# A change to a kernel

A Trainium2 kernel in raw Bass. Each change is traced through the code before it is run; then its result is given, and at the end why.

## The inputs

The reference program's inputs, by name, type and shape:

~~~text
x: float32 [3125, 128]
src: int32 [53125]
dst: int32 [53125]
edge_type_64: int32 [53125]
L0_gnn_W_self: float32 [128, 128]
L0_gnn_b_self: float32 [128]
L0_gnn_W_msg: float32 [128, 128]
L0_gnn_b_msg: float32 [128]
L0_gnn_rel_emb: float32 [64, 128]
L1_gnn_W1_l: float32 [128, 128]
L1_gnn_W1_r: float32 [128, 128]
L1_gnn_b1: float32 [128]
L1_gnn_W2_l: float32 [128, 128]
L1_gnn_W2_r: float32 [128, 128]
L1_gnn_b2: float32 [128]
~~~

## The kernel

This version passes the check below. Parts that the changes do not touch are left out, as marked.

~~~python
from contextlib import ExitStack
import math
import numpy as np
import concourse.bass as bass
from concourse import mybir
ALU = mybir.AluOpType
ACT = mybir.ActivationFunctionType
AX = mybir.AxisListType
F32 = mybir.dt.float32
F16 = mybir.dt.float16
I32 = mybir.dt.int32
P = 128
N = 3125
D = 128
E = 53125
RELATIONS = 64
REL_ROW = P - RELATIONS
GROUP = 4
PAIR = 2
PAIRS = GROUP // PAIR
TILES = 416
GROUPS = TILES // GROUP
FULL_TILES = E // P
REST = E - FULL_TILES * P
SLOTS = 3
RING = 2
BLOCKS = (N + P - 1) // P
# ... lines 28 to 31 left out
TILE_C = BLOCKS * TILE_W
# ... lines 33 to 37 left out
CHUNK = 512
CHUNKS = (N + CHUNK - 1) // CHUNK
LAST = N - CHUNK * (CHUNKS - 1)
SUB = CHUNK // P
EVEN = [(SUB * c, SUB) for c in range(CHUNKS - 1)] + [(BLOCKS - 1, 1)]
ENDING = EVEN[:-2] + [EVEN[-1], (BLOCKS - 1 - SUB, SUB - 1), (BLOCKS - 2, 1)]
PLAN = [(layer, *chunk) for layer, chunks in enumerate((EVEN, EVEN, ENDING)) for chunk in chunks]
ALL_CHUNKS = len(PLAN)
SPLIT = 2048.0
SCALE = 256.0
LOADED = 2
NEXT = 4
TYPE_AT, LOW_AT, M_AT = 0, P, 2 * P
HOT_C = M_AT + TILE_C
PLACED, FROM_BASE = range(2)
PIECE, PIECES = 64, 3
assert RELATIONS == PIECE and REL_ROW + PIECES * PIECE == M_AT
THIRD_SLOT = 14
PART = 256
MARGIN = 22
EARLY_PARTS = 11
# ... lines 59 to 65 stand in the diff
LOW_FROM = 10
LOW_LATE = 3
def low_piece(block):
    return next(k for k, (first, end) in enumerate(LOW_PIECES) if first <= block < end)
def products_of(part):
    if part:
        return [(b, which) for b in range(BLOCKS) for which in range(2)]
    return [(b, 0) for b in range(BLOCKS)] + [
        (b, 1) for first, end in LOW_PIECES for b in range(first, end)]
def spread():
# ... lines 76 to 82 stand in the diff
            for t in some:
                tiles[k][t] = group
        first, count = at, 0
        if part < EARLY_PARTS and group > READY[part]:
            count = min(max(room, 0), 2 * BLOCKS - at)
        products.append((part, first, first + count))
        at += count
        if at == 2 * BLOCKS:
            if part % 2:
                k = part // 2
# ... lines 93 to 95 left out
                else:
                    waiting += [(group + 2 + t, k, 6, (t,)) for t in range(SUB)]
            part, at = part + 1, 0
# ... lines 99 to 114 left out
def layer_of(q):
    return PLAN[q][0]
def chunk_of(q):
    return q - layer_of(q) * CHUNKS
def first_tile(q):
    return PLAN[q][1]
def tiles_of(q):
    return PLAN[q][2]
def nodes_of(q):
    return min(N, (first_tile(q) + tiles_of(q)) * P) - first_tile(q) * P
def short(q):
    return first_tile(q) == BLOCKS - 1
def hot_slot(group):
    return group % 2 if group < THIRD_SLOT else (group - THIRD_SLOT + 2) % SLOTS
def hot_before(group):
    return max((g for g in range(group) if hot_slot(g) == hot_slot(group)), default=-1)
def slot_of(q):
    return q % 2 if q >= EARLY else 0
def before(q):
# ... lines 134 to 141 stand in the diff
                w2_l, w2_r, b_self, b_msg, b1, b2, x1_dram, h_dram, out):
    with ExitStack() as ctx:
        def sb(name, shape, dtype=F32):
            return ctx.enter_context(nc.sbuf_tensor(name, shape, dtype))
        def sem(name):
            return ctx.enter_context(nc.semaphore(name))
        base_i = sb("base", [P, GROUPS], I32)
        place_i = sb("place", [P, GROUPS, GROUP], I32)
        A = sb("counts", [P, BLOCKS, WIDTH], F16)
        table0 = sb("table0", [P, BLOCKS, 2, D], F16)
        table1 = sb("table1", [P, BLOCKS, 2, D], F16)
        hot = sb("hot", [P, SLOTS - 1, PAIRS, HOT_C, PAIR], F16)
        iota = sb("iota", [P, TILE_C, PAIR], F16)
        iota_type = sb("iota_type", [P, PAIRS, TYPE_W, PAIR], F16)
        edge = sb("edges", [P, 2, TILES], F16)
        edge_row = sb("edge_rows", [P, TILES // PAIR, PIECES, PAIR], F16)
        next_node = sb("next_node", [P, GROUPS], F16)
        next_block = sb("next_block", [P, GROUPS], F16)
        next_hot = sb("next_hot", [P, 2, BLOCKS, NEXT], F16)
# ... lines 161 to 167 stand in the diff
        scaled_flat = sb("scaled", [P, CHUNK])
        new_first = sb("new_first", [P, CHUNK])
        degree = sb("degree", [P, BLOCKS])
        rdeg = sb("rdeg", [P, BLOCKS])
        stats = sb("stats", [P, SUB, 6])
        moments = sb("moments", [P, SUB, 2])
        small = sb("small", [P, 16])
        std, offset = small[:, 0:SUB], small[:, SUB:2 * SUB]
# ... lines 176 to 178 left out
        peaks = sb("peaks", [P, PEAKS])
        stage_x = table1[:].rearrange("p b s d -> p (b s d)").bitcast(F32).rearrange(
            "p (b d) -> p b d", d=D)
        whole = A[:].rearrange("p b w -> p (b w)")
        lists = whole.bitcast(I32).rearrange("p (b w) -> p b w", b=BLOCKS)
        src_i, dst_i, type_i, block_i, first_i, start_i, offset_i = (
            lists[:, block, WIDTH // 2 - TILES:WIDTH // 2] for block in range(7))
        third_at = EARLY * SUB - SUB
        third_hot = table1[:, third_at:BLOCKS].rearrange("p b s d -> p (b s d)")[
            :, 0:PAIRS * HOT_C * PAIR].rearrange("p (h c t) -> p h c t", h=PAIRS, t=PAIR)
        hot_slots = (hot[:, 0], hot[:, 1], third_hot)
        later = hot[:].rearrange("p s h c t -> p (s h c t)").bitcast(F32)
        weights_later = later[:, 0:4 * D].rearrange("p (k d) -> p k d", d=D)
        sum_second = later[:, 4 * D:4 * D + CHUNK]
        new_second = later[:, 4 * D + CHUNK:4 * D + 2 * CHUNK]
# ... lines 194 to 201 stand in the diff
        over = stats[:].rearrange("p t s -> p (t s)")[:, 0:PEAKS]
        def by_tile(buffer):
            return buffer.rearrange("p (g t) -> p g t", t=GROUP)
        def sum_T(q):
            return (sum_first[:], sum_second)[slot_of(q)]
        def x_T(q):
# ... lines 208 to 213 stand in the diff
        def rows(buffer, q):
            return buffer[0:LAST, 0, :] if short(q) else buffer[:, 0:tiles_of(q), :]
        def weight(layer, which):
            return weights_first[:, which, :] if layer == 0 else weights_later[
                :, 2 * (layer - 1) + which, :]
        def table_in(q):
            return (table0, table1, table0)[layer_of(q)]
        def table_out(q):
            return (table1, table0)[layer_of(q)]
        def table_rows(table, q, part):
            first = first_tile(q)
            if short(q):
                return table[part * REL_ROW:part * REL_ROW + LAST, first, 0, :]
            return table[:, first:first + tiles_of(q), part, :]
        ps = ctx.enter_context(nc.psum_tensor("ps", [P, 8, 512], F32))
# ... lines 229 to 235 stand in the diff
            return (6, 2)[slot_of(q)]
        def window(group, half):
            count = HALVES[half].stop - HALVES[half].start
            return ps[:, 2 * (group % RING) + half, 0:count * GROUP_W].rearrange(
                "p (b w) -> p b w", w=GROUP_W)
        def relations(group):
            return ps[:, 2 * (group % RING) + 1, REL_C:REL_C + GROUP_W]
        def own_rows(q):
            return ps[:, OWN_BANKS[q % 3], :].rearrange("p (t d) -> p t d", d=D)
        def dense_rows(q):
            if short(q):
                return ps[0:LAST, dense_bank(q), 0:D]
            return ps[:, dense_bank(q), 0:tiles_of(q) * D].rearrange("p (t d) -> p t d", d=D)
# ... lines 249 to 253 left out
        weights_in = sem("weights_in")
        late_weights_in = sem("late_weights_in")
        stacked = sem("stacked")
        constants = sem("constants")
# ... lines 258 to 263 left out
        x_lo = sem("x_lo")
        weights_ready = sem("weights_ready")
# ... lines 266 to 268 left out
        copied = [sem(f"copied{k}") for k in range(2)]
        waited = sem("waited")
        agg_done = sem("agg_done")
# ... lines 272 to 281 stand in the diff
        preset_step = sem("preset_step")
        preset_done = sem("preset_done")
        dense_done = sem("dense_done")
# ... lines 285 to 291 left out
        lo_ready = sem("lo_ready")
# ... lines 293 to 335 left out
        G_DENSE = slice(P, P + D)
# ... lines 337 to 385 left out
        def general_sync(sp, found):
            def general():
                for to, given in ((g_src, src_t), (g_dst, dst_t), (g_type, type_t)):
                    sp.dma_start(to, given).then_inc(gs_edges, 16)
                for k, w in enumerate((w_msg, w_self, w1_l, w1_r, w2_l, w2_r)):
                    sp.dma_start(g_weights[:, k, :], w).then_inc(gs_edges, 16)
                sp.wait_ge(gs_setup, 3)
                for row, k, b in ((0, 0, b_self), (32, 0, b_msg), (0, 1, b1), (0, 2, b2)):
                    sp.dma_start(g_bias[row:row + 1, k, :], b).then_inc(gs_edges, 16)
                for layer, (source, sink) in enumerate(((x, x1_dram), (x1_dram, h_dram),
                                                        (h_dram, out))):
                    def step(tile, size, layer=layer, source=source, sink=sink):
# ... lines 398 to 400 left out
                        sp.dma_start(g_own[0:size], source[span, :]).then_inc(gs_own, 16)
# ... lines 402 to 404 left out
                        sp.dma_start(sink[span, :], g_new[0:size]).then_inc(gs_stored, 16)
                    node_tiles(sp, step)
                sp.wait_ge(gs_stored, 16 * 3 * BLOCKS)
            if_over(sp, found, general)
        def general_gpsimd(pool):
            def general():
# ... lines 411 to 423 left out
                for layer, source in enumerate((x, x1_dram, h_dram)):
                    hold(pool, gs_stored, 16 * BLOCKS * layer)
                    def step(tile, _, layer=layer, source=source):
# ... lines 427 to 444 left out
        def general_scalar(act):
            def general():
                for layer in range(3):
                    act.wait_ge(gs_pass, layer + 2)
                    def step(tile, size, layer=layer):
# ... lines 450 to 468 left out
        def general_tensor(pe):
            def general():
                pe.wait_ge(gs_setup, 7)
                pe.wait_ge(gs_edges, G_LOADS)
                for k in range(4):
                    hold(pe, gs_pass, k)
                    hold(pe, gs_row, BLOCKS * (k - 1))
                    def step(tile, first, k=k):
# ... lines 477 to 481 left out
                        for c in range(CHUNKS):
                            nodes = CHUNK if c < CHUNKS - 1 else LAST
                            last = nc.tensor.matmul(
# ... lines 485 to 487 left out
                        last.then_inc(gs_counted, 1)
# ... lines 489 to 492 left out
                    def dense(tile, size, layer=k - 1):
# ... lines 494 to 498 left out
                        to = ps[0:size, 7, G_DENSE]
# ... lines 500 to 509 left out
        def general_vector(dve):
            def general():
# ... lines 512 to 518 left out
                for k in range(4):
                    def step(tile, _, k=k):
# ... lines 521 to 541 left out
                    def rows_of(tile, size, layer=k - 1):
# ... lines 543 to 563 left out
                        nc.vector.tensor_scalar(y, y, g_moments[0:size, 0:1], g_std[0:size],
                                                ALU.subtract, ALU.mult).then_inc(gs_row, 1)
# ... lines 566 to 569 left out
        def _(sp):
            def load_turned(q):
                first = q * CHUNK
                sp.dma_start(x_T(q)[:, 0:nodes_of(q)], x_turned[:, first:first + nodes_of(q)]
                             ).then_inc(turned_in[q % 2], 16)
            def stack_counts(q):
                columns = slice(q * CHUNK, q * CHUNK + nodes_of(q))
                sp.wait_ge(agg_done, q + 1)
# ... lines 578 to 583 stand in the diff
            cut = BLOCKS // 2
            for half, span in enumerate((slice(0, cut), slice(cut, BLOCKS))):
                sp.dma_start(stage_x[:, span, :].rearrange("p b d -> p (b d)"),
                             x_rows[:, span.start * D:span.stop * D]).then_inc(x_in[half], 16)
            load_turned(0)
            for k, w in enumerate((w_msg, w_self)):
                sp.dma_start(weights_first[:, k, :], w).then_inc(weights_in, 16)
            for to, b in ((bias_first[:, 0, :], b_self), (bias_msg, b_msg),
                          (bias_first[:, 1, :], b1)):
                sp.dma_start(to, b.rearrange("o d -> (o d)").partition_broadcast(P)
                             ).then_inc(weights_in, 16)
            load_turned(1)
            for q in range(2, EARLY):
                sp.wait_ge(dense_done, q - 1)
# ... lines 598 to 600 left out
            sp.wait_ge(dense_done, EARLY)
            load_turned(EARLY)
            stack_counts(POSTED)
            wait_copied(sp, GROUPS)
            for k, w in enumerate((w1_l, w1_r, w2_l, w2_r)):
# ... lines 606 to 616 stand in the diff
                if not short(q):
                    to = to.rearrange("(t p) d -> p t d", p=P)
                sp.dma_start(to, rows(new(q), q)).then_inc(rows_stored[slot_of(q)], 16)
            found = load_flag(sp, mybir.EngineType.SP)
            for slot in range(2):
                sp.wait_ge(rows_stored[slot], stored_in(slot))
            general_sync(sp, found)
        @block.gpsimd
        def _(pool):
            nc.gpsimd.memset(most_type[:], float(RELATIONS - 1)).then_inc(constants, 1)
            nc.gpsimd.iota(iota[:], [[1, TILE_C], [0, PAIR]], base=0, channel_multiplier=0,
                           allow_small_or_imprecise_dtypes=True).then_inc(constants, 1)
            for t in range(GROUP):
                nc.gpsimd.iota(iota_type[:, t // PAIR, :, t % PAIR], [[1, TYPE_W]],
                               base=TYPE_COL[t], channel_multiplier=0,
                               allow_small_or_imprecise_dtypes=True).then_inc(constants, 1)
            nc.gpsimd.memset(ident, 0.0).then_inc(constants, 1)
            nc.gpsimd.memset(rel_ones[:], 0.0).then_inc(constants, 1)
            nc.gpsimd.memset(eps_col[:], EPS).then_inc(constants, 1)
            nc.gpsimd.memset(ones_col[:], 1.0).then_inc(constants, 1)
            nc.gpsimd.memset(degree[:], MOST_EDGES / 2).then_inc(constants, 1)
            nc.gpsimd.memset(peaks[:], 0.0).then_inc(constants, 1)
            pool.wait_ge(constants, 12)
            nc.gpsimd.affine_select(out=ident, in_=ident, compare_op=ALU.not_equal,
                                    fill=1.0, base=0, pattern=[[-1, P]],
                                    channel_multiplier=1).then_inc(constants, 1)
            pool.wait_ge(constants, 13)
            nc.gpsimd.memset(rel_ones[REL_ROW:P, :], 1.0).then_inc(constants, 1)
            general_gpsimd(pool)
        @block.scalar
        def _(act):
# ... lines 648 to 651 left out
            act.wait_ge(constants, 1)
# ... lines 653 to 658 left out
            def x_piece(piece):
# ... lines 660 to 663 left out
                nc.scalar.activation(table0[:, span, 0, :], stage_x[:, span], ACT.Copy,
                                     scale=SCALE).then_inc(x_hi, 1)
            def lead(q):
                nodes = nodes_of(q)
                act.wait_ge(agg_done, q + 1)
                if before(q) >= 0:
                    act.wait_ge(messages_done, before(q) + 1)
                if q == EARLY:
# ... lines 672 to 684 stand in the diff
                act.wait_ge(rdeg_ready, min(q, CHUNKS - 1) + 1)
                if q and layer_of(q - 1) == 1:
                    act.wait_ge(rows_ready, q)
# ... lines 688 to 700 stand in the diff
                if q:
                    act.wait_ge(rows_ready, q)
                nc.scalar.activation(std[0:part, 0:tiles_of(q)],
                                     moments[0:part, 0:tiles_of(q), 1],
                                     ACT.Sqrt, bias=eps_col[0:part]).then_inc(std_ready, 1)
# ... lines 706 to 709 left out
            def normalise(q, tiles):
                act.wait_ge(offset_ready, q + 1)
                for t in tiles:
                    last = nc.scalar.activation(new(q)[:, t], new(q)[:, t], ACT.Identity,
                                                bias=offset[:, t:t + 1], scale=std[:, t:t + 1])
                if t + 1 == SUB:
                    last.then_inc(rows_ready, 1)
            def high(q):
                act.wait_ge(rows_ready, q + 1)
                nc.scalar.activation(table_rows(table_out(q), q, 0), rows(new(q), q), ACT.Copy,
                                     scale=SCALE).then_inc(hi_ready, 1)
            act.wait_ge(base_ready, 1)
            for group in range(GROUPS):
# ... lines 723 to 727 left out
                for half in range(2):
                    act.wait_ge(counted[half], group + 1)
                    if group:
                        act.wait_ge(copied[half], group)
                    nc.scalar.copy(A[:, HALVES[half], bass.ds(bases[group % 8], GROUP_W)],
# ... lines 733 to 738 stand in the diff
                for k in range(EARLY):
                    behind = group - LAST_TILE[k]
                    if behind == 2:
                        scale(k)
                    elif behind == 8:
                        root(k)
                    elif 12 <= behind < 12 + SUB:
                        normalise(k, [behind - 12])
                    elif behind == 12 + SUB:
                        high(k)
            for q in range(EARLY, ALL_CHUNKS):
# ... lines 750 to 757 stand in the diff
                    gate(q - 1)
                else:
                    root(q - 1)
# ... lines 761 to 767 stand in the diff
            general_scalar(act)
        @block.tensor
        def _(pe):
# ... lines 771 to 776 left out
            def count(group, places):
# ... lines 778 to 785 left out
                def types(t):
                    column = slice(TYPE_COL[t], TYPE_COL[t] + TYPE_W)
                    return nc.tensor.matmul(
# ... lines 789 to 791 left out
                        skip_group_check=True)
# ... lines 793 to 800 left out
                for t in range(GROUP):
                    last = blocks(0, t)
                    if t + 1 < GROUP:
                        types(t)
                last.then_inc(counted[0], 1)
# ... lines 806 to 812 left out
                if not ends:
                    share(1)
                    nc.tensor.matmul(relations(then)[:, 0:1], row(tiles[-1], TYPE_AT, P),
                                     next_node[:, group:group + 1], start=False, stop=False,
                                     skip_group_check=True).then_inc(released, 1)
            def aggregate_part(part, first, end):
                q, at = part // 2, part % 2 * PART
                if first == 0 and end:
                    if part < EARLY_PARTS:
                        wait_copied(pe, READY[part])
# ... lines 823 to 826 left out
                for k in range(first, end):
                    b, which = products_of(part)[k]
                    if part == 0 and which:
                        pe.wait_ge(x_lo, low_piece(b) + 1)
                    last = nc.tensor.matmul(
# ... lines 832 to 834 left out
                if first < end == 2 * BLOCKS and at:
                    last.then_inc(agg_done, 1)
            def aggregate(q, blocks):
                table, nodes = table_in(q), nodes_of(q)
                at = first_tile(q) * P
                for b in blocks:
                    if q >= CHUNKS and chunk_of(q) == 0 and b % SUB == 0:
                        pe.wait_ge(lo_ready, (layer_of(q) - 1) * CHUNKS + b // SUB + 1)
                    if b == 0 and summed_before(q) >= 0:
                        pe.wait_ge(sum_ready, summed_before(q) + 1)
                    both = q >= CHUNKS and b + 1 == BLOCKS
                    if both and q == CHUNKS:
                        pe.wait_ge(stacked, 16 * CHUNKS)
                    for which in range(1 if both else 2):
                        last = nc.tensor.matmul(
                            ps[:, sums_bank(q), 0:nodes], table[:, b, which, :],
                            A[:, b, at:at + nodes], start=b == which == 0,
                            stop=b + 1 == BLOCKS and (both or which == 1),
# ... lines 853 to 875 stand in the diff
                if q == 0:
                    pe.wait_ge(own_stored, POSTED)
                for t in range(tiles_of(q)):
                    size, tile = min(P, nodes_of(q)), q * SUB + t
                    last = nc.tensor.matmul(
                        ps[0:size, DEG, tile:tile + 1],
                        A[:, BLOCKS - 1, tile * P:tile * P + size], rel_ones[:, 0:1],
                        start=True, stop=True)
                last.then_inc(deg_done, 1)
# ... lines 885 to 895 stand in the diff
                messages(q, tiles)
                if q >= POSTED:
                    own_later(q, tiles)
            def messages(q, tiles):
                layer, size = layer_of(q), min(P, nodes_of(q))
                if 0 in tiles:
                    pe.wait_ge(sum_ready, q + 1)
                    if q == 0:
                        pe.wait_ge(own_stored, POSTED)
# ... lines 905 to 911 stand in the diff
                        ps[0:size, messages_bank(q), t * D:(t + 1) * D], sum_T(q)[:, at],
                        weight(layer, 0), start=True, stop=True)
                if t + 1 == tiles_of(q):
                    sent.then_inc(messages_done, 1)
            def own_later(q, tiles):
                layer, size = layer_of(q), min(P, nodes_of(q))
                if 0 in tiles:
                    if q >= CHUNKS:
                        pe.wait_ge(own_ready, q - CHUNKS + 1)
                    else:
                        wait_turned(q)
                    if before(q) >= 0:
                        pe.wait_ge(y_ready, before(q) + 1)
                    pe.wait_ge(preset_done, q + 1 - POSTED)
                for t in tiles:
                    at = slice(t * P, t * P + size)
                    to = ps[0:size, dense_bank(q), t * D:(t + 1) * D]
                    last = nc.tensor.matmul(to, x_T(q)[:, at], weight(layer, 1), start=False,
                                            stop=False, skip_group_check=True)
                if t + 1 == tiles_of(q):
                    last.then_inc(dense_done, 1)
            def all_tiles(q):
                return range(tiles_of(q))
            def open_bank(bank):
                pe.wait_ge(constants, 2)
# ... lines 937 to 942 stand in the diff
                if group % LOADED == 0:
                    places = nc.values_load_multi_w_load_instructions(
# ... lines 945 to 949 left out
                if group in OWN:
                    own(OWN.index(group))
                for k in range(EARLY):
                    if group in TILE[k]:
                        dense(k, [t for t in range(SUB) if TILE[k][t] == group])
# ... lines 955 to 959 left out
            open_bank(dense_bank(EARLY))
# ... lines 961 to 965 left out
            for q in range(CHUNKS, ALL_CHUNKS):
                if not short(q):
# ... lines 968 to 974 stand in the diff
                        cut *= 2
# ... lines 976 to 982 stand in the diff
                    nc.tensor.matmul(ps[0:1, DEG, 0:1], any_over[:], ones_col[:],
                                     start=True, stop=True).then_inc(over_counted, 1)
            messages(ALL_CHUNKS - 1, all_tiles(ALL_CHUNKS - 1))
            general_tensor(pe)
        @block.vector
        def _(dve):
            nc.vector.memset(next_node[:, GROUPS - 1:GROUPS], 0.0)
            nc.vector.memset(next_block[:, GROUPS - 1:GROUPS], 0.0)
            for slot in range(SLOTS - 1):
                nc.vector.memset(hot_slots[slot][:, :, TYPE_AT:TYPE_AT + REL_ROW, :], 0.0)
            for bank in range(2 * RING):
                last = nc.vector.memset(ps[:, bank, :], 0.0)
            last.then_inc(cleared, 1)
# ... lines 996 to 1025 left out
            nc.vector.scalar_tensor_tensor(by_pair(1), in_pairs(block_i), -float(P), in_pairs(src_i),
                                           ALU.mult, ALU.add).then_inc(prep, 1)
            dve.wait_ge(prep, 6)
            nc.vector.scalar_tensor_tensor(edge[:, PLACED, :], block_i, float(TILE_W),
                                           offset_i, ALU.mult, ALU.add).then_inc(prep, 1)
# ... lines 1031 to 1039 left out
            dve.wait_ge(constants, 6)
            def one_hots(group):
                rows = hot_slots[hot_slot(group)]
                pairs = slice(group * PAIRS, (group + 1) * PAIRS)
                if group == THIRD_SLOT:
                    dve.wait_ge(x_lo, LOW_LATE)
# ... lines 1046 to 1064 left out
                nc.vector.tensor_tensor(
                    rows[:, :, TYPE_AT + REL_ROW:M_AT, :].rearrange(
                        "p h (k c) t -> p h k c t", c=PIECE),
                    iota[:, 0:PIECE, :].unsqueeze(1).unsqueeze(1).to_broadcast(
                        [P, PAIRS, PIECES, PIECE, PAIR]),
                    edge_row[:, pairs].unsqueeze(3).to_broadcast(
                        [P, PAIRS, PIECES, PIECE, PAIR]), ALU.is_equal)
                nc.vector.tensor_tensor(
                    rows[:, :, M_AT:M_AT + TILE_C, :],
                    iota[:].unsqueeze(1).to_broadcast([P, PAIRS, TILE_C, PAIR]),
                    edge[:, PLACED, group * GROUP:(group + 1) * GROUP].rearrange(
                        "p (h t) -> p h t", t=PAIR).unsqueeze(2).to_broadcast(
                        [P, PAIRS, TILE_C, PAIR]), ALU.is_equal).then_inc(v_hot, 1)
            def x_piece(piece):
                span = slice(*LOW_PIECES[piece])
                dve.wait_ge(x_hi, (span.stop - 1) // X_PIECE + 1)
# ... lines 1081 to 1099 stand in the diff
                dve.wait_ge(deg_done, k + 1)
                if k:
                    dve.wait_ge(deg_step, 2 * k)
                nc.vector.tensor_copy(degree[0:part, tiles], ps[0:part, DEG, tiles]
# ... lines 1104 to 1109 left out
            def preset(q):
                layer, size = layer_of(q), min(P, nodes_of(q))
                bias = bias_last[0:size] if layer == 2 else bias_first[0:size, layer, :]
                if q == 2 * CHUNKS:
                    dve.wait_ge(late_weights_in, 80)
                if not short(q):
                    bias = bias.unsqueeze(1).to_broadcast([P, tiles_of(q), D])
# ... lines 1117 to 1123 stand in the diff
                nc.vector.scalar_tensor_tensor(
                    dense_rows(q), table_rows(table1, q, 0), 1.0 / SCALE, bias,
                    ALU.mult, ALU.add).then_inc(preset_step, 1)
                dve.wait_ge(preset_step, chunk_of(q) + 1)
# ... lines 1128 to 1141 stand in the diff
                    dve.wait_ge(own_stored, q + 1)
                else:
                    dve.wait_ge(dense_done, q + 1)
                if before(q) >= 0:
                    dve.wait_ge(hi_ready, min(before(q) + 1, 2 * CHUNKS))
                    if before(q) < 2 * CHUNKS:
                        dve.wait_ge(lo_ready, before(q) + 1)
                    else:
                        dve.wait_ge(rows_stored[slot_of(q)], 16 * (chunk_of(q) // 2))
                from_own = stage_x[:, q * SUB:(q + 1) * SUB] if q < POSTED else dense_rows(q)
                nc.vector.tensor_tensor(rows(new(q), q), from_own, rows(scaled, q), ALU.add
                                        ).then_inc(y_ready, 1)
            def measure(q):
                size = min(P, nodes_of(q))
                dve.wait_ge(y_ready, q + 1)
                for t in range(tiles_of(q)):
                    last = nc.vector.bn_stats(stats[0:size, t], new(q)[0:size, t])
                last.then_inc(ln_step, 1)
            def combine(q):
# ... lines 1161 to 1164 left out
                for t in range(tiles_of(q)):
                    last = nc.vector.bn_aggr(moments[0:size, t], stats[0:size, t])
                last.then_inc(ln_step, 1)
# ... lines 1168 to 1172 left out
            def displace(q):
                dve.wait_ge(ln_step, 3 * normalised(q) + 3)
                nc.vector.scalar_tensor_tensor(offset[:], moments[:, :, 0], -1.0, std[:],
                                               ALU.mult, ALU.mult).then_inc(offset_ready, 1)
            def normalise(q, tiles):
                n, size = normalised(q), min(P, nodes_of(q))
                dve.wait_ge(ln_step, 3 * n + 3)
                for t in tiles:
                    last = nc.vector.tensor_scalar(
                        new(q)[0:size, t], new(q)[0:size, t], moments[0:size, t, 0:1],
                        std[0:size, t:t + 1], ALU.subtract, ALU.mult)
                if t + 1 == tiles_of(q):
                    last.then_inc(rows_ready, 1)
            def swish(q):
                dve.wait_ge(sigmoid_done, chunk_of(q) + 1)
                nc.vector.tensor_tensor(rows(new(q), q), rows(new(q), q), rows(scaled, q),
                                        ALU.mult).then_inc(rows_ready, 1)
# ... lines 1190 to 1195 left out
            def low(q):
# ... lines 1197 to 1201 left out
                ).then_inc(lo_ready, 1)
            def check_edges():
# ... lines 1204 to 1207 left out
                nc.vector.memset(checks[:, FULL_TILES:TILES], 0.0).then_inc(check_step, 1)
# ... lines 1209 to 1222 left out
                nc.vector.scalar_tensor_tensor(within[0:REST, early:GROUPS, GROUP - 1],
# ... lines 1224 to 1226 left out
                                               ALU.add, ALU.subtract).then_inc(check_step, 1)
# ... lines 1228 to 1236 left out
                nc.vector.tensor_scalar(within[0:REST, early:GROUPS, GROUP - 1],
                                        from_base[0:REST, early:GROUPS, GROUP - 1],
                                        middle, None, ALU.add).then_inc(check_step, 1)
# ... lines 1240 to 1269 left out
                for h in range(EARLY_PARTS):
                    end = READY[h + 1] if h + 1 < EARLY_PARTS else GROUPS
                    last = nc.vector.memset(floors[:, READY[h]:end], float(PART * (h + 1)))
                last.then_inc(check_step, 1)
# ... lines 1274 to 1276 left out
                nc.vector.tensor_scalar(
                    peaks[:, 6:7], base_i[:, GROUPS - 1:GROUPS], -1.0, float(N - TILE_W),
                    ALU.mult, ALU.add).then_inc(check_step, 1)
# ... lines 1280 to 1286 left out
                                        apply_absolute_value=True).then_inc(check_step, 1)
            CHECKS = 20
            for group in range(GROUPS):
# ... lines 1290 to 1297 stand in the diff
                    behind = group - LAST_TILE[k]
                    if behind == 6:
                        add_up(k)
                    elif behind == 7:
                        measure(k)
                    elif behind == 8:
                        combine(k)
                    elif behind == 11:
                        invert(k)
                    elif behind == 12:
# ... lines 1308 to 1326 stand in the diff
                                     (slice(2, 3), 0.0), (slice(3, 5), float(TILE_W)),
                                     (slice(5, 7), 0.0), (slice(7, 8), MOST_VALUE),
                                     (slice(8, 9), MOST_EDGES / 2 - 1),
                                     (slice(9, 10), (TYPE_W - 1) / 2),
                                     (slice(10, PEAKS), MOST_VALUE / SCALE)):
# ... lines 1332 to 1334 left out
                    nc.vector.memset(table0[REL_ROW:P, BLOCKS - 1], 0.0)
                    nc.vector.tensor_scalar(degree[:], degree[:], -MOST_EDGES / 2, None, ALU.add
                                            ).then_inc(deg_step, 1)
                    dve.wait_ge(deg_step, 2 * CHUNKS + 1)
                    nc.vector.tensor_reduce(peaks[:, 8:9], degree[:], AX.X, ALU.max,
                                            apply_absolute_value=True).then_inc(check_step, 1)
                if q == 2 * CHUNKS:
                    dve.wait_ge(check_step, CHECKS + 1 + CHUNKS)
                    nc.vector.tensor_tensor(over, peaks[:], limits, ALU.is_gt
                                            ).then_inc(over_step, 1)
# ... lines 1345 to 1353 stand in the diff
                else:
                    measure(q)
                    combine(q)
                    invert(q)
# ... lines 1358 to 1363 stand in the diff
            general_vector(dve)
def kernel(**inputs):
    import concourse.bacc as bacc
# ... lines 1367 to 1370 left out
    def edges(a, pad):
        a = np.asarray(a)
        padded = np.full(TILES * P, pad, a.dtype)
        padded[0:E] = a
        return padded.reshape(TILES, P).T
    dst = edges(inputs["dst"], NO_NODE)
    nodes = np.asarray(inputs["x"])
# ... lines 1378 to 1403 left out
~~~

## The check

Each version is built for the chip and then run in the instruction-level simulator with its race detector on. The run must end, and the outputs must be finite and agree with the reference within bounds. A version can fail by a data race, a semaphore race, a deadlock, NaN or inf, wrong values, a read of memory that it has not written, or a refusal by the build. The simulator fills memory that was never written with NaN and refuses most reads of bytes that still belong to an earlier tile.

## Change 1, to the kernel above

~~~diff
--- before.py
+++ after.py
@@ -59,7 +59,8 @@
 READY = [math.ceil((PART * (h + 1) + MARGIN) * E / (N * P * GROUP)) for h in range(EARLY_PARTS)]
 EARLY = EARLY_PARTS // 2
 POSTED = EARLY - 1
-OWN = (6, 8, 10, 17)
+BIASED = (5, 7, 9, 15)
+OWN = (7, 9, 11, 18)
 STORED = (15, 18, 19, 20)
 OWN_BANKS = (6, 7, 5)
 LOW_PIECES = ((16, 19), (19, 22), (22, 25), (0, 4), (4, 8), (8, 12), (12, 16))
@@ -76,7 +77,7 @@
     products, done, tiles = [], [0] * EARLY, [[0] * SUB for _ in range(EARLY)]
     part, at, waiting = 0, 0, []
     for group in range(GROUPS):
-        room = 0 if group in OWN else 8
+        room = 0 if group in OWN else 6 + group % 2
         if waiting and waiting[0][0] <= group:
             k, cost, some = waiting.pop(0)[1:]
             room -= cost
@@ -134,8 +135,11 @@
     return q - 1 if q < EARLY else -1 if q == EARLY else q - 2
 def summed_before(q):
     return q - 1 if q <= EARLY else -1 if q == EARLY + 1 else q - 2
+OPENED = 4
 def stored_in(slot):
     return 16 * ((len(ENDING) + 1 - slot) // 2)
+def turned_slot(q):
+    return (q - CHUNKS) % 2
 def normalised(q):
     return q if layer_of(q) == 0 else q - CHUNKS
 def gnn_program(nc, x, x_rows, x_turned, src_t, dst_t, type_t, first_dst, rel_emb, w_msg, w_self, w1_l, w1_r,
@@ -161,7 +165,6 @@
         window_hot = sb("window_hot", [P, 2, NEXT * PAIRS, TYPE_W, PAIR], F16)
         weights_first = sb("weights_first", [P, 2, D])
         bias_first = sb("bias_rows", [P, 2, D])
-        ident_h = sb("ident_h", [P, P], F16)
         rel_ones = sb("rel_ones", [P, 2], F16)
         sum_first = sb("sum_first", [P, CHUNK])
         own_T = sb("own_T", [P, CHUNK])
@@ -194,8 +197,11 @@
         checks = later[:, 4 * D + 2 * CHUNK:4 * D + 2 * CHUNK + TILES]
         steps = later[:, 4 * D + 2 * CHUNK + TILES:4 * D + 2 * CHUNK + TILES + GROUPS]
         bias_last = later[:, 4 * D + 2 * CHUNK + TILES + GROUPS:][:, 0:D]
-        ident_stacked = later[:, 5 * D + 2 * CHUNK + TILES + GROUPS:].bitcast(F16)[:, 0:LAST]
-        assert 5 * D + 2 * CHUNK + TILES + GROUPS + P // 4 <= (SLOTS - 1) * HOT_C * GROUP // 2
+        assert 5 * D + 2 * CHUNK + TILES + GROUPS <= (SLOTS - 1) * HOT_C * GROUP // 2
+        edge_room = edge_row[:].rearrange("p h k t -> p (h k t)")
+        turned_rows = ((window_hot[:].rearrange("p n h w t -> p (n h w t)")[:, 0:CHUNK],
+                        iota[:].rearrange("p c t -> p (c t)")[:, 0:CHUNK]),
+                       (edge_room[:, 0:CHUNK], edge_room[:, CHUNK:2 * CHUNK]))
         ident = new_first[:, 0:P]
         bias_msg = scaled_flat[:, 0:D]
         limits = next_block[:].bitcast(F32)[:, 0:PEAKS]
@@ -208,6 +214,9 @@
             if q < CHUNKS:
                 return sum_first[:] if q < POSTED and q % 2 else own_T[:]
             return sum_T(q)[:, P:P + LAST] if short(q) else own_T[:]
+        def turned_by(q):
+            return 16 * sum(1 if short(k) else 2 * tiles_of(k)
+                            for k in range(CHUNKS + turned_slot(q), q + 1, 2))
         def new(q):
             return (new_first[:], new_second)[slot_of(q)].rearrange("p (t d) -> p t d", d=D)
         scaled = scaled_flat[:].rearrange("p (t d) -> p t d", d=D)
@@ -229,7 +238,6 @@
         DEG = 7
         def sums_bank(q):
             return 4 if q <= EARLY or slot_of(q) else 0
-        TURN = 3
         def messages_bank(q):
             return (5, 1)[slot_of(q)]
         def dense_bank(q):
@@ -272,10 +280,11 @@
         deg_done = sem("deg_done")
         deg_step = sem("deg_step")
         rdeg_ready = sem("rdeg_ready")
-        turned = sem("turned")
+        turned = [sem(f"turned{k}") for k in range(2)]
         sum_ready = sem("sum_ready")
         own_ready = sem("own_ready")
         own_stored = sem("own_stored")
+        own_biased = sem("own_biased")
         messages_done = sem("messages_done")
         messages_scaled = sem("messages_scaled")
         opened = sem("opened")
@@ -578,6 +587,20 @@
                 sp.wait_ge(deg_done, q + 1)
                 sp.dma_start(A[REL_ROW:REL_ROW + LAST, BLOCKS - 1, columns],
                              A[0:LAST, BLOCKS - 1, columns]).then_inc(stacked, 16)
+            def turn_rows(q):
+                sp.wait_ge(lo_ready, q - CHUNKS + 1)
+                if q > CHUNKS + 1:
+                    sp.wait_ge(own_ready, q - CHUNKS - 1)
+                to = turned_rows[turned_slot(q)]
+                first = first_tile(q)
+                for t in range(tiles_of(q)):
+                    sp.dma_start(to[0][:, t * P:(t + 1) * P],
+                                 table_in(q)[:, first + t, 0, :], transpose=True
+                                 ).then_inc(turned[turned_slot(q)], 16)
+                    if not short(q):
+                        sp.dma_start(to[1][:, t * P:(t + 1) * P],
+                                     table_in(q)[:, first + t, 1, :], transpose=True
+                                     ).then_inc(turned[turned_slot(q)], 16)
             sp.dma_start(dst_i, dst_t).then_inc(dst_in, 16)
             sp.dma_start(src_i, src_t).then_inc(src_in, 16)
             sp.wait_ge(src_in, 16)
@@ -606,11 +629,17 @@
                 sp.dma_start(weights_later[:, k, :], w).then_inc(late_weights_in, 16)
             sp.dma_start(bias_last, b2.rearrange("o d -> (o d)").partition_broadcast(P)
                          ).then_inc(late_weights_in, 16)
+            sp.wait_ge(opened, OPENED)
+            turn_rows(CHUNKS)
             stack_counts(EARLY)
             sp.wait_ge(dense_done, EARLY + 1)
             load_turned(EARLY + 1)
             stack_counts(EARLY + 1)
+            for q in range(CHUNKS + 1, 2 * CHUNKS + 2):
+                turn_rows(q)
             for q in range(2 * CHUNKS, ALL_CHUNKS):
+                if q + 2 < ALL_CHUNKS:
+                    turn_rows(q + 2)
                 sp.wait_ge(rows_ready, q + 1)
                 first = first_tile(q) * P
                 to = out[first:first + nodes_of(q), :]
@@ -672,13 +701,6 @@
                     wait_copied(act, GROUPS)
                 nc.scalar.activation(sum_T(q)[:, 0:nodes], ps[:, sums_bank(q), 0:nodes],
                                      ACT.Copy, scale=1.0 / SCALE).then_inc(sum_ready, 1)
-            def turn_out(q):
-                nodes = nodes_of(q)
-                act.wait_ge(turned, q + 1 - CHUNKS)
-                if not short(q):
-                    act.wait_ge(dense_done, q)
-                nc.scalar.copy(x_T(q)[:, 0:nodes], ps[:, TURN, 0:nodes]
-                               ).then_inc(own_ready, 1)
             def scale(q):
                 part = min(P, nodes_of(q))
                 act.wait_ge(messages_done, q + 1)
@@ -688,13 +710,24 @@
                 elif q:
                     act.wait_ge(y_ready, q)
                 else:
-                    act.wait_ge(weights_ready, 3)
+                    act.wait_ge(weights_ready, 2)
                 for t in range(tiles_of(q)):
                     tile = first_tile(q) + t
                     last = nc.scalar.activation(
                         scaled[0:part, t], ps[0:part, messages_bank(q), t * D:(t + 1) * D],
                         ACT.Copy, scale=rdeg[0:part, tile:tile + 1])
                 last.then_inc(messages_scaled, 1)
+            def bias_own(q):
+                act.wait_ge(weights_ready, 2)
+                if q == 0:
+                    act.wait_ge(opened, 3)
+                nc.scalar.copy(own_rows(q), bias_first[:, 0, :].unsqueeze(1).to_broadcast(
+                    [P, SUB, D])).then_inc(own_biased, 1)
+            def store_own(q):
+                act.wait_ge(dense_done, q + 1)
+                act.wait_ge(x_lo, low_piece(q * SUB) + 1)
+                nc.scalar.copy(stage_x[:, q * SUB:(q + 1) * SUB], own_rows(q)
+                               ).then_inc(own_stored, 1)
             def root(q):
                 part = min(P, nodes_of(q))
                 act.wait_ge(ln_step, 3 * normalised(q) + 2)
@@ -733,6 +766,12 @@
                                    window(group, half)).then_inc(copied[half], 1)
                 if group < X_PIECES:
                     x_piece(group)
+                if group in STORED:
+                    store_own(STORED.index(group))
+                if group in BIASED:
+                    if BIASED.index(group) == 3:
+                        act.wait_ge(own_stored, 1)
+                    bias_own(BIASED.index(group))
                 for k in range(EARLY):
                     if group == DONE[k]:
                         lead(k)
@@ -750,8 +789,6 @@
                 ahead = CHUNKS <= q and not short(q)
                 if not ahead:
                     lead(q)
-                    if q >= CHUNKS:
-                        turn_out(q)
                 if q > EARLY:
                     scale(q - 1)
                 if layer_of(q - 1) == 1:
@@ -761,7 +798,6 @@
                 if layer_of(q - 1) < 2:
                     high(q - 1)
                 if ahead:
-                    turn_out(q)
                     lead(q)
             scale(ALL_CHUNKS - 1)
             root(ALL_CHUNKS - 1)
@@ -853,23 +889,6 @@
                             skip_group_check=True)
                     if b + 1 == BLOCKS:
                         last.then_inc(agg_done, 1)
-            def turn(q):
-                if q == CHUNKS:
-                    pe.wait_ge(weights_ready, 3)
-                else:
-                    pe.wait_ge(own_ready, q - CHUNKS)
-                both = short(q)
-                if both:
-                    pe.wait_ge(weights_ready, 4)
-                for t in range(tiles_of(q)):
-                    size = min(P, nodes_of(q))
-                    for part in range(1 if both else 2):
-                        last = nc.tensor.matmul(
-                            ps[:, TURN, t * P:t * P + size],
-                            table_in(q)[:, first_tile(q) + t, part, :],
-                            ident_stacked if both else ident_h[:, 0:size],
-                            start=part == 0, stop=both or part == 1, skip_group_check=True)
-                last.then_inc(turned, 1)
             def wait_turned(q):
                 pe.wait_ge(turned_in[q % 2], 16 * (q // 2 + 1))
             def count_degrees(q):
@@ -885,11 +904,10 @@
             def own(q):
                 wait_turned(q)
                 pe.wait_ge(weights_ready, 1)
-                if q > 2:
-                    pe.wait_ge(own_stored, q - 2)
+                pe.wait_ge(own_biased, q + 1)
                 for t in range(SUB):
                     last = nc.tensor.matmul(own_rows(q)[:, t], x_T(q)[:, t * P:(t + 1) * P],
-                                            weight(0, 1), start=t == 0, stop=False,
+                                            weight(0, 1), start=False, stop=False,
                                             skip_group_check=True)
                 last.then_inc(dense_done, 1)
             def dense(q, tiles):
@@ -905,7 +923,7 @@
                     if before(q) >= 0:
                         pe.wait_ge(messages_scaled, before(q) + 1)
                     if q == CHUNKS:
-                        pe.wait_ge(late_weights_in, 80)
+                        pe.wait_ge(weights_ready, 3)
                 for t in tiles:
                     at = slice(t * P, t * P + size)
                     sent = nc.tensor.matmul(
@@ -937,6 +955,8 @@
                 nc.tensor.matmul(ps[:, bank, :], iota[:, 0:P // PAIR, :],
                                  iota[:, 0:CHUNK // PAIR, :], start=True, stop=False,
                                  skip_group_check=True).then_inc(opened, 1)
+            for bank in OWN_BANKS:
+                open_bank(bank)
             pe.wait_ge(cleared, 1)
             pe.wait_ge(place_ready, 1)
             for group in range(GROUPS):
@@ -968,7 +988,6 @@
                     cut = 2 * SUB if chunk_of(q) == 0 or tiles_of(q) == 1 else SUB
                     aggregate(q, range(0, cut))
                     dense(q - 1, all_tiles(q - 1))
-                    turn(q)
                     if q == ALL_CHUNKS - 1:
                         aggregate(q, range(cut, 2 * cut))
                         own_later(q, all_tiles(q))
@@ -976,7 +995,6 @@
                     aggregate(q, range(cut, BLOCKS))
                 else:
                     aggregate(q, range(BLOCKS))
-                    turn(q)
                     dense(q - 1, all_tiles(q - 1))
                 if q == 2 * CHUNKS + 2:
                     pe.wait_ge(any_ready, 1)
@@ -1081,19 +1099,13 @@
                 nc.vector.scalar_tensor_tensor(
                     table0[:, span, 1, :], stage_x[:, span], SCALE, table0[:, span, 0, :],
                     ALU.mult, ALU.subtract).then_inc(x_lo, 1)
-            def constant(step):
-                if step == 0:
-                    dve.wait_ge(constants, 14)
-                    dve.wait_ge(weights_in, 16 * 5)
-                    nc.vector.tensor_tensor(weights_first[:, 1, :], weights_first[:, 1, :],
-                                            ident, ALU.add).then_inc(weights_ready, 1)
-                elif step == 1:
-                    nc.vector.tensor_tensor(bias_first[:, 0, :], bias_first[:, 0, :], bias_msg,
-                                            ALU.add).then_inc(weights_ready, 1)
-                elif step == 2:
-                    nc.vector.tensor_scalar(ident_h[:], ident, 1.0 / SCALE, None, ALU.mult
-                                            ).then_inc(weights_ready, 1)
-            CONSTANTS = (4, 14, 21)
+            def constant():
+                dve.wait_ge(constants, 14)
+                dve.wait_ge(weights_in, 16 * 5)
+                nc.vector.tensor_tensor(weights_first[:, 1, :], weights_first[:, 1, :],
+                                        ident, ALU.add).then_inc(weights_ready, 1)
+                nc.vector.tensor_tensor(bias_first[:, 0, :], bias_first[:, 0, :], bias_msg,
+                                        ALU.add).then_inc(weights_ready, 1)
             def degrees(k):
                 tiles = slice(k * SUB, k * SUB + tiles_of(k))
                 part = min(P, nodes_of(k))
@@ -1117,7 +1129,7 @@
                 if before(q) >= 0:
                     dve.wait_ge(y_ready, before(q) + 1)
                 else:
-                    dve.wait_ge(opened, 1)
+                    dve.wait_ge(opened, OPENED)
                 if layer < 2:
                     nc.vector.tensor_copy(dense_rows(q), bias).then_inc(preset_done, 1)
                     return
@@ -1128,14 +1140,17 @@
                 nc.vector.scalar_tensor_tensor(
                     dense_rows(q), table_rows(table1, q, 1), 1.0 / SCALE, dense_rows(q),
                     ALU.mult, ALU.add).then_inc(preset_done, 1)
-            def store_own(q):
-                dve.wait_ge(dense_done, q + 1)
-                dve.wait_ge(weights_ready, 2)
-                dve.wait_ge(x_lo, low_piece(q * SUB) + 1)
-                nc.vector.tensor_tensor(
-                    stage_x[:, q * SUB:(q + 1) * SUB], own_rows(q),
-                    bias_first[:, 0, :].unsqueeze(1).to_broadcast([P, SUB, D]), ALU.add
-                ).then_inc(own_stored, 1)
+            def join(q):
+                dve.wait_ge(turned[turned_slot(q)], turned_by(q))
+                if not short(q):
+                    dve.wait_ge(dense_done, q)
+                    high, low_bits = (part[:, 0:nodes_of(q)] for part in turned_rows[turned_slot(q)])
+                else:
+                    dve.wait_ge(messages_done, before(q) + 1)
+                    both = turned_rows[turned_slot(q)][0]
+                    high, low_bits = both[:, 0:LAST], both[:, REL_ROW:REL_ROW + LAST]
+                nc.vector.tensor_tensor(x_T(q)[:, 0:nodes_of(q)], high, low_bits, ALU.add
+                                        ).then_inc(own_ready, 1)
             def add_up(q):
                 dve.wait_ge(messages_scaled, q + 1)
                 if q < POSTED:
@@ -1290,8 +1305,8 @@
                 one_hots(group)
                 if 0 <= group - LOW_FROM < len(LOW_PIECES):
                     x_piece(group - LOW_FROM)
-                if group in CONSTANTS:
-                    constant(CONSTANTS.index(group))
+                if group == 4:
+                    constant()
                 for k in range(EARLY):
                     if group == TILE[k][0] + 4:
                         degrees(k)
@@ -1308,19 +1323,19 @@
                         displace(k)
                     elif behind == 19:
                         low(k)
-                if group in STORED:
-                    store_own(STORED.index(group))
                 if group == LAST_TILE[POSTED - 1] + 9:
                     preset(POSTED)
             wait_copied(dve, GROUPS)
-            nc.vector.tensor_tensor(ident_stacked, ident_h[:, 0:LAST],
-                                    ident_h[:, REL_ROW:REL_ROW + LAST], ALU.add
-                                    ).then_inc(weights_ready, 1)
             nc.vector.memset(table1[32:REL_ROW, BLOCKS - 1], 0.0)
             nc.vector.memset(table1[REL_ROW:P, BLOCKS - 1], 0.0)
             for q in range(EARLY - 1, ALL_CHUNKS):
                 if EARLY <= q < CHUNKS:
                     degrees(q)
+                if q == CHUNKS - 1:
+                    dve.wait_ge(late_weights_in, 80)
+                    nc.vector.tensor_scalar(weights_later[:, 1:4:2, :], weights_later[:, 1:4:2, :],
+                                            1.0 / SCALE, None, ALU.mult
+                                            ).then_inc(weights_ready, 1)
                 if q == CHUNKS:
                     dve.wait_ge(agg_done, CHUNKS)
                     for at, most in ((slice(0, 1), (TILE_W - 1) / 2), (slice(1, 2), -1.0),
@@ -1345,9 +1360,14 @@
                     dve.wait_ge(over_step, 1)
                     nc.vector.tensor_reduce(any_over[:], over, AX.X, ALU.max
                                             ).then_inc(any_ready, 1)
+                joins = CHUNKS <= q + 1 < ALL_CHUNKS
+                if joins and short(q + 1):
+                    join(q + 1)
                 if q + 1 < ALL_CHUNKS:
                     preset(q + 1)
                 add_up(q)
+                if q + 2 == ALL_CHUNKS:
+                    join(q + 1)
                 if layer_of(q) == 1:
                     swish(q)
                     peak(q)
@@ -1358,6 +1378,8 @@
                     normalise(q, range(tiles_of(q)))
                 if layer_of(q) < 2:
                     low(q)
+                if joins and not short(q + 1) and q + 2 < ALL_CHUNKS:
+                    join(q + 1)
                 if q == 2 * CHUNKS + 3:
                     dve.wait_ge(over_counted, 1)
                     nc.vector.tensor_copy(flag[0:1, :], ps[0:1, DEG, 0:1]).then_inc(flag_ready, 1)
~~~

### Trace

1. Hunks in order.
- OWN becomes (7,9,11,18), and BIASED (5,7,9,15) is new.
- `spread` room becomes 6 or 7.
- OPENED=4 and `turned_slot` are new.
- ident_h and ident_stacked go. `turned_rows` views window_hot, iota and edge_row.
- `turned_by` is added, TURN (bank 3) goes, `turned` becomes two semaphores, own_biased is new.
- SP gains `turn_rows`, which uses DMA transposes.
- ACT loses `turn_out` and gains `bias_own` and `store_own`.
- PE loses `turn`; `own` uses start=False; three more `open_bank` calls.
- DVE: `constant` shrinks, `store_own` moves out, `join` is new, weights_later[1,3] are scaled by 1/256.

2. Constants. CHUNKS=7, LAST=53, BLOCKS=25, EARLY=5, POSTED=4. Layer 1 is q 7..13. Layer 2 is 14..18, then 19 (block 24, short), 20 (blocks 20..22) and 21 (block 23). ALL_CHUNKS=22.

3. `spread`. READY is 10, 18, 27, 35, 44, 52, 61, 69, 78, 86, 95. Part 0 gets 6 products at group 12, 7 at 13, 6, 7, 6, 7, none at 18, 7, then 4: done at 20. Part 1 fills 21..28. Does part 9 still end before group 104, and does LAST_TILE[3]+19 stay within 103? Without dense costs part 7 ends at 77 and part 9 at 94. If every chunk takes the printed cost of 6 per tile, part 5 ends at 68, part 7 at 88 and part 9 is unfinished at 103. Which chunks take that branch is decided in left-out lines 93 to 95. At cost 2 per tile part 7 ends at 79 and `low(3)` still fits. This stays a real risk that the printed lines do not decide.

4. Opening banks 6, 7, 5. `open_bank` waits constants 2, which covers the iota write, then writes all 512 columns and 128 partitions with start=True. By the Trainium skill's PSUM page, this sets the bits, and ScalarE writes do not alter them. `bias_own(0)` waits opened 3, so the bias lands after all three openings, and `own` with start=False adds onto it. The clearing start=True degree matmul in bank 7 comes only after `pe.wait_ge(own_stored, POSTED)`.

5. Bank 6 is reused by q=3. At ACT group 15, `store_own(0)` precedes `act.wait_ge(own_stored, 1)` and `bias_own(3)`. PE at group 18 waits own_biased 4. `preset(4)` takes bank 6 after y_ready 4, hence after own_stored 4. Messages in bank 5 also wait own_stored 4.

6. Can ACT block in the group loop? Group 5 needs weights_ready 2, given by DVE at group 4 after constants 14 (the Pool count is 1+1+4+6+1+1=14) and weights_in 80. Group 15 needs dense_done 1 (PE group 7) and x_lo 4 (DVE group 13). Group 20 needs dense_done 4 (PE group 18) and x_lo 7 (DVE group 16). Each producer position is earlier in group order, so no cycle appears.

7. `store_own` writes stage_x blocks 4q..4q+3. DVE's reads end with x_lo `low_piece(q*SUB)+1`, which is waited. third_hot starts at block 16, above blocks 0..15. `add_up` waits own_stored q+1.

8. bias_msg and ident lie in scaled and new_first. `scale(0)` now waits weights_ready 2, which covers the last bias_msg read; ident_h no longer needs a third step. The ident read is an earlier DVE instruction than `add_up(0)`, and weights_ready 2 comes before it through messages_scaled.

9. Transpose operands. All are F16, 128 by 128, SBUF to SBUF, on SP alone. The DMA page of the Trainium skill asks for a 2-byte type, a partition multiple of 16 and HWDGE; these hold. One stream avoids the two-stream corruption. Column offsets of 256 bytes keep 32-byte alignment within each buffer; the bases are not printed. edge_row holds 208*3*2=1248 elements, above 1024. iota holds at least 512, since `open_bank` reads that many. window_hot holds 32*TYPE_W, and TYPE_W is unseen.

10. Overwriting iota. `turn_rows(7)` waits opened 4, the last being `open_bank(dense_bank(EARLY))` after the group loop; SP has also waited for all copies. This closes against PE's printed reads and the one-hot reads. Any read of edge_row in the check code is in left-out lines.

11. Slot reuse and counts. `turn_rows(9)` waits own_ready 1 = join(7); in general q-8 means join(q-2), and joins run in ascending order. turned_by(7)=128, turned_by(9)=256, turned_by(13)=6*64+... is corrected here: slot 0 holds 7, 9, 11, 13, giving 128*3+16=400. Slot 0 then gets 15, 17, 19 and 21: 528, 656, 672, 704. Each wait is the full total of everything issued so far in its slot, so partial increments cannot meet it.

12. q=19 waits lo_ready 13, but block 24 comes from `low(13)`, count 14. Is that a race? The same call waits own_ready 11, which is join(17), and join(17) follows `low(13)` on DVE. The Trainium skill gives DVE as strict FIFO, and the PE wait on lo_ready 14 for aggregate(14) precedes dense_done 17, which join(17) itself waits. That semaphore chain closes it.

13. Short transpose. Rows 53..63 and 117..127 of table1 block 24 were zeroed by the two memsets. `join` uses columns 0..52 and 64..116, matching high and low at REL_ROW=64. table0 rows 64..127 are zeroed at q=7.

14. `join` destinations. For q=7, dense_done 7 frees own_T. For q=13, x_T is sum_T columns 128..180, freed by messages_done 12, and lead(13) writes columns 0..52 only. lead(15) overwrites them after agg_done 16, behind own_later(13) on PE. For q=21 dense_done 21 is awaited after `add_up(20)`, and own_later(20) does not depend on it.

15. SP order. SP issues 7, then 8..15, then q+2 for 14..19, reaching 21. turn(15) needs join(13), issued at the head of DVE q=12. turn(17) precedes the store of 15 and needs join(15), at DVE q=14. turn(21) needs join(19), at the head of DVE q=18. `add_up(16)` needs the store of 14, which follows turn(16), whose wait is join(14). No cycle. stack_counts(5) sits behind turn(7), which needs only lo_ready 1 and opened 4.

16. Scaling. High plus low equals 256*x; weights 1 and 3 are divided by 256 after late_weights_in 80. PE waits weights_ready 3 at q=7, and counts 1, 2, 3 are in order. Values agree.

17. Forecast. Every printed handshake has a closing line. The riskiest new access is the transpose into iota, closed by `sp.wait_ge(opened, OPENED)`. The open risk is the slower schedule of step 3. A pass is more likely.

Verdict before the run: it passes the check (chance of passing: 62 in 100).

### Result

The version deadlocked.

~~~text
DeadlockException: Deadlock detected!
simulate(): machine quiescent with 5 timeline(s) still parked — deadlock:
  The program has branches, so an instruction said to be still to come may never run.
  Core 0: SP is stuck at I-236 (EventSemaphore, just before kernel.py:597): lo_ready (Sem149) is 14 and must be >= 15. Everything found on this core that adds to it has run; DVE I-12063 (TensorScalarPtr, kernel.py:1214) is the last in program order.
  Core 0: ACT is stuck at I-2815 (EventSemaphore, just before kernel.py:736): ln_step (Sem144) is 39 and must be >= 41. DVE I-12259 (BNStats, kernel.py:1173) would add 1, but comes 4 instructions after I-12254, where DVE is stuck; 5 more instructions would add to it.
  Core 0: PE is stuck at I-10919 (EventSemaphore, just before kernel.py:947): own_ready (Sem133) is 14 and must be >= 15. DVE I-12255 (TensorTensor, kernel.py:1152) would add 1, but comes 1 instruction after I-12254, where DVE is stuck.
  Core 0: DVE is stuck at I-12254 (EventSemaphore, just before kernel.py:1152): turned0 (Sem130) is 672 and must be >= 704. SP I-237 (DmaTransposeAnt, kernel.py:597) would add 16, but comes 1 instruction after I-236, where SP is stuck; 1 more instruction would add to it.
  Core 0: PL is stuck at I-12575 (EventSemaphore): barrier_Pool_Activation_PE_DVE_SP_gather (Sem96) is 0 and must be >= 4. SP I-12572 (Drain, just after kernel.py:414) would add 1, but comes 89 instructions after I-236, where SP is stuck; 3 more instructions would add to it.
~~~

## Trying a fix

SP is parked in `turn_rows` with lo_ready at 14 and 15 required. DVE calls `low(q)` only for `layer_of(q) < 2`, so q 0 to 13 give 14 increments in all. The added line `sp.wait_ge(lo_ready, q - CHUNKS + 1)` asks 21 - 7 + 1 = 15 at q=21. ENDING splits the last layer into eight chunks, which a count from seven does not fit. The unissued two transposes leave turned0 at 672 of 704, so DVE stops in `join(21)`; PE lacks own_ready 15 and ACT lacks ln_step 41. A repair can cap the wait at 2 * CHUNKS. Chunk 21 reads block 23, written by `low(12)`, so 14 suffices. Another `low` would have no table to write, since `table_out` has only two. The printed hi_ready wait in `add_up` already has this cap.

~~~diff
--- before.py
+++ after.py
@@ -589,5 +589,5 @@
                              A[0:LAST, BLOCKS - 1, columns]).then_inc(stacked, 16)
             def turn_rows(q):
-                sp.wait_ge(lo_ready, q - CHUNKS + 1)
+                sp.wait_ge(lo_ready, min(q - CHUNKS + 1, 2 * CHUNKS))
                 if q > CHUNKS + 1:
                     sp.wait_ge(own_ready, q - CHUNKS - 1)
~~~

Only q=21 changes: it asks 14, already reached, then own_ready 13 from `join(19)`, also reached. Its two transposes bring turned0 from 672 to exactly 704, so `join(21)` and own_ready 15 follow. Chunk 19 still asks 13, but own_ready 11 orders it behind `low(13)`. Nothing new is allocated. What remains is a value error or a race that only a completed run would show. Chance of passing: 88 in 100.

The patched version passed the check.

The run confirms that the cap lets every chunk finish; the patched version was not run on a chip. It cures the fault and gives up no part of the change. Chunks 20 and 21 ask one count more than `low(12)` supplies, which is slight extra order. Chunk 19 still asks 13 although its block comes from `low(13)`, and relies on own_ready 11; a threshold taken from `first_tile(q)` would name the right producer there directly.

## Why change 1 failed

The deciding rule comes from the code: a wait may not exceed the total of its increments. Before the change, PE's `turn(q)` had no `lo_ready` wait of its own. It followed the waits in `aggregate`, whose threshold `(layer_of(q) - 1) * CHUNKS + b // SUB + 1` goes by block and never passes 14. By that count a chip would hang too (not run).

The trace in hindsight. Step 15 stopped short. It says "turn(21) needs join(19)" and concludes "No cycle", and both statements hold. For q=21 it checked only `own_ready` and assumed that the first wait in the same function could be met. No cycle was needed for a hang.

Step 12 came closest. It computed the same formula for q=19 as 13, saw that it named the wrong producer, and tested only for a race. Its ordering chain holds, and the patched version still rests on it. Two more values of q gave 15, while `if layer_of(q) < 2:` before `low(q)` showed where the increments end.

Step 17's "Every printed handshake has a closing line" was false. Step 3's worry about a missing `low(3)` did not come true. Step 11's totals for slot 0 of the turned semaphores were right.

To carry over. When a new loop waits on a semaphore with a threshold computed from its index, evaluate it at the last index and compare it with the total of all increments. Where chunks are reordered, as in `ENDING`, derive the threshold from the blocks read rather than from the chunk's position.
